# A change to a kernel

A Trainium2 kernel in raw Bass. Each change is traced through the code before it is run; then its result is given, and at the end why.

## The inputs

From the reference program:

~~~python
kernel_name = 'mk_prb_d2_jaxref_r8_79e052'
~~~

The reference program's inputs, by name, type and shape:

~~~text
L0_attn_x: float32 [2, 1024, 256]
L0_attn_A_log: float32 [256, 16]
L0_attn_D_param: float32 [256]
L0_attn_x_proj_w: float32 [160, 256]
L0_attn_dt_proj_w: float32 [256, 128]
L0_attn_dt_proj_b: float32 [256]
L0_ffn_router_w: float32 [8, 256]
L0_ffn_gate_w: float32 [8, 176, 256]
L0_ffn_up_w: float32 [8, 176, 256]
L0_ffn_down_w: float32 [8, 256, 176]
L1_attn_wq_sem: float32 [256, 1024]
L1_attn_wk_sem: float32 [256, 1024]
L1_attn_wq_geo: float32 [256, 1024]
L1_attn_wk_geo: float32 [256, 1024]
L1_attn_wv: float32 [256, 2048]
L1_attn_wo: float32 [2048, 256]
L1_attn_gate_logit: float32 [16]
L1_ffn_gate_w: float32 [60, 256]
L1_ffn_shared_gate_w: float32 [1, 256]
L1_ffn_w13: float32 [60, 352, 256]
L1_ffn_w2: float32 [60, 256, 176]
L1_ffn_se_gate_up_w: float32 [1408, 256]
L1_ffn_se_down_w: float32 [256, 704]
~~~

## The kernel

This version passes the check below. Parts that the changes do not touch are left out, as marked.

~~~python
from contextlib import ExitStack
import numpy as np
import concourse.bass as bass
from concourse import mybir
F32 = mybir.dt.float32
F32R = mybir.dt.float32r
BF16 = mybir.dt.bfloat16
I32 = mybir.dt.int32
U32 = mybir.dt.uint32
ALU = mybir.AluOpType
ACT = mybir.ActivationFunctionType
AX = mybir.AxisListType
P = 128
BATCH, SEQ, D = 2, 1024, 256
T = BATCH * SEQ
NT = T // P
DC = D // P
NG = 4
GT = NT // NG
# ... lines 20 to 25 left out
INNER = 176
IC = INNER // 2
K1 = 4
SHARED_H = 704
SHC = -(-SHARED_H // P)
# ... lines 31 to 33 left out
RING = 4
ZERO_ROWS = 1024
GU_BANK, DN_BANK = (5, 3), (7, 2)
HEADS, QK = 16, 64
# ... lines 38 to 43 left out
def log1p_quadratics():
    z = (np.cos(np.pi * (np.arange(200) + 0.5) / 200) + 1) / 2
    f = np.log1p(z) / z
    p = np.polynomial.Chebyshev.fit(z, f, 8, domain=[0, 1], w=1 / f).convert(kind=np.polynomial.Polynomial)
    roots = [r for r in p.roots() if r.imag > 0]
# ... lines 49 to 55 stand in the diff
            return ctx.enter_context(nc.sbuf_tensor(name, shape, dt))
        def sem(name):
            return ctx.enter_context(nc.semaphore(name))
        def dram(name, shape, dt=F32):
            return nc.dram_tensor(name, shape, dt).ap()
        ps = ctx.enter_context(nc.psum_tensor("ps", [P, 8, 512], F32))
# ... lines 62 to 68 left out
        xr = sb("xr", [P, NT, D])
        xn = sb("xn", [P, NT, D])
        ident = sb("ident", [P, P])
        ident_b = sb("ident_b", [P, P], BF16)
        before = sb("before", [P, P], BF16)
# ... lines 74 to 83 left out
        def sb0(name, shape, dt=F32):
            return base0.enter_context(nc.sbuf_tensor(name, shape, dt))
# ... lines 86 to 178 left out
        shared_memory = {
            'w13r0': hc_flat[:, 0:w13_size].rearrange("p (r c n) -> p r c n", r=RING, c=DC),
            'xs0': hc_flat[:, w13_size:w13_size + RING * D].rearrange("p (r d) -> p r d", r=RING)}
        ring_buffers(R0, 0, lambda name, shape, dt=F32: shared_memory[name] if name in shared_memory else sb0(name, shape, dt))
        base0.close()
        def sbk(name, shape, dt=F32):
            return ctx1.enter_context(nc.sbuf_tensor(name, shape, dt))
# ... lines 186 to 200 stand in the diff
        slot_w = sbk("slot1", [P, K1, NT], U32)
        weight_w = sbk("weight1", [P, NT, 8])
# ... lines 203 to 219 stand in the diff
        fence = sba("fence", [P, 1])
        maskb = sba("maskb", [P, P], BF16)
        over = ExitStack()
# ... lines 223 to 229 stand in the diff
        route_buffers(R1, 1, E1, K1, lambda n, sh, dt=F32: over2.enter_context(nc.sbuf_tensor(n, sh, dt)), E1 + 1,
                            lambda n, sh, dt=F32: kept[n], E1 + 1)
        over2.close()
        att.close()
        over3 = ExitStack()
        def sbm(name, shape, dt=F32):
            return over3.enter_context(nc.sbuf_tensor(name, shape, dt))
        ring_buffers(R1, 1, lambda n, sh, dt=F32: early[n] if n in early else sbm(n, sh, dt))
# ... lines 238 to 289 left out
        s_split = sem("xn1_split")
        s_wraw = sem("head_weights_loaded")
# ... lines 292 to 309 stand in the diff
        s_staged = sem("token_tile_staged")
        s_rot = sem("rotation_added")
        s_qr = sem("qk_rounded")
        s_ql = sem("qk_split")
        s_rinv = sem("sums_inverted")
# ... lines 315 to 317 left out
        R1.shared_added = sem('shared_added')
# ... lines 319 to 329 left out
        def w(eng, s, value):
            if not isinstance(value, int) or value > 0:
                eng.wait_ge(s, value)
        PAIRS = STATES // 2
        def state_pairs(eng, body, after_first=lambda b: None):
# ... lines 335 to 339 left out
        def route_dve(v, r, meanwhile=lambda part: None):
# ... lines 341 to 346 left out
            for c in range(NT // 8):
                cols = ps[:, 4 + c, 0:8 * r.LW].rearrange("p (i e) -> p i e", e=r.LW)
# ... lines 349 to 381 left out
            half = r.E // 2
# ... lines 383 to 396 left out
        def route_pe(pe, r):
            pe.wait_ge(r.m_ready, 1)
            half = r.E // 2
# ... lines 400 to 426 left out
        def tile_steps(eng, r, fn, near_end=None):
# ... lines 428 to 449 left out
        def experts_sp(sp, r, first_tokens=lambda: None, then=lambda: None):
# ... lines 451 to 582 left out
        def shared_splits(g):
            def first():
                g.wait_ge(s_shw, 32)
            def piece(m):
                if m < 2 * DC * 2:
                    sl = (slice(None), m // 4, slice((m % 4) * 352, (m % 4 + 1) * 352))
                    split_piece(g, m, sh_raw13[sl], sh13[0][sl], sh13[1][sl])
                else:
                    sl = (slice(None), slice((m % 2) * 3, (m % 2) * 3 + 3))
                    split_piece(g, m, sh_raw2[sl], sh2[0][sl], sh2[1][sl])
            return [lambda: None, first] + [lambda m=m: piece(m) for m in range(SHARED_SPLITS)]
        def shared_gate_up(pe, n):
            rows, block, j = rows_of(n), n // SHC, n % SHC
            w(pe, s_shh, n - 1)
            for part in range(2):
                cols = slice(part * SHARED_H + j * P, part * SHARED_H + j * P + rows)
# ... lines 599 to 603 left out
        def shared_down(pe, n):
# ... lines 605 to 608 left out
            for tile in range(4):
                bank, cols = total_bank(block, tile)
# ... lines 611 to 636 left out
        def shared_dve(v):
            done = [0]
            def add_results(count):
                for n in range(done[0], min(done[0] + count, NT * K1)):
# ... lines 641 to 645 left out
                    v.scalar_tensor_tensor(xr[:, i, :], R1.got[:, n % 4, :], R1.weight[:, i, k:k + 1], xr[:, i, :],
                                           ALU.mult, ALU.add).then_inc(R1.added, 1)
                    done[0] = n + 1
            added_blocks = [0]
            def add_block(block):
                v.wait_ge(s_shdn, SHC * (block + 1))
                w(v, R1.added, done[0])
                for tile in range(4):
                    i = 4 * block + tile
                    bank, cols = total_bank(block, tile)
                    v.scalar_tensor_tensor(xr[:, i, :], ps[:, bank, cols], R1.weight[:, i, K1:K1 + 1], xr[:, i, :],
                                           ALU.mult, ALU.add).then_inc(R1.shared_added, 1)
                added_blocks[0] = block + 1
            for n in range(UNITS):
# ... lines 660 to 662 left out
                v.scalar_tensor_tensor(sh_ga[0:rows, n % 2], sh_th[0:rows, n % 2], 1.0, ps[0:rows, gate, :], ALU.add, ALU.mult).then_inc(s_shg, 1)
                v.wait_ge(s_shg, n + 1)
                w(v, s_shhr, n - 1)
                v.scalar_tensor_tensor(sh_h[0:rows, n % 2], sh_ga[0:rows, n % 2], 0.5, ps[0:rows, up, :], ALU.mult, ALU.mult).then_inc(s_shh, 1)
# ... lines 667 to 670 left out
                v.tensor_tensor(sh_hl[0:rows, n % 3], sh_h[0:rows, n % 2], sh_hr[0:rows, n % 3].bitcast(F32), ALU.subtract).then_inc(s_shhl, 1)
                if n >= SHC and n % SHC == 2:
                    add_block(n // SHC - 1)
# ... lines 674 to 699 stand in the diff
            return pe.matmul(out_ap, a_r, b_l, start=False, stop=stop)
        def att_pe(pe):
            def scores(it, qt, buf):
                w(pe, s_exp, 8 * it + qt - 1)
                if qt == 4:
                    w(pe, s_ql, 4 * it + 4)
                if qt == 8:
                    w(pe, s_ql, 4 * it + 6)
                qn = qt % 8
                bank = 2 * (qt % 2)
                for c in range(0, qn + 1, 4):
                    cols = min(4, qn + 1 - c) * P
                    o = ps[:, bank + c // 4, 0:cols]
                    qs = slice(qn * P, (qn + 1) * P)
                    ks = slice(c * P, c * P + cols)
                    last = three(pe, o, qkr[:, buf, 0, qs], qkl[:, buf, 0, qs], qkr[:, buf, 1, ks], qkl[:, buf, 1, ks],
                                 True, qn // 4 != c // 4)
# ... lines 717 to 855 stand in the diff
            act.wait_ge(s_w1, 3)
# ... lines 857 to 883 stand in the diff
            v.tensor_tensor(soft, R1.logit[:, :, 0:E1], top0.to_broadcast([P, NT, E1]), ALU.subtract).then_inc(s_w1, 1)
            v.tensor_tensor(R1.weight[:, :, 0:K1], R1.top[:, :, 0:K1], top0.to_broadcast([P, NT, K1]), ALU.subtract).then_inc(s_w1, 1)
            v.memset(R1.weight[:, :, K1:], 0.0).then_inc(s_w1, 1)
            v.wait_ge(s_w1a, 3)
            v.tensor_reduce(R1.weight[:, :, 5], soft, AX.X, ALU.add).then_inc(s_w1, 1)
            v.tensor_scalar(R1.weight[:, :, K1], R1.weight[:, :, K1], 1.0, None, ALU.add).then_inc(s_w1, 1)
            v.wait_ge(s_w1, 5)
            v.reciprocal(R1.weight[:, :, K1:6], R1.weight[:, :, K1:6]).then_inc(s_w1, 1)
            v.wait_ge(s_w1, 6)
# ... lines 893 to 1014 stand in the diff
                    g.indirect_dma_start(R1.slots, bass.IndirectOffsetOnAxis(ap=slot_cols[:, k:k + 1], axis=0),
                                         staged[:], None).then_inc(R1.scattered, 16)
                g.wait_ge(R1.scattered, 32 * it + 32)
# ... lines 1018 to 1033 stand in the diff
            for g in range(NG):
                sp.dma_start(xr[:, g * GT:(g + 1) * GT, :],
                             x_in[g * GT * P:(g + 1) * GT * P, :].rearrange("(i p) d -> p i d", p=P)).then_inc(s_x[g], 16)
# ... lines 1037 to 1042 left out
            def c_row(b, j):
                for q in range(2):
                    it = 2 * j + q
                    w(sp, s_hc, 2 * it - 2)
                    sp.dma_start(crow[:, q, :], c_rows[bass.ds(it - b * STATES, 1), b * SEQ:(b + 1) * SEQ]
                                 .to_broadcast([P, SEQ])).then_inc(s_crow[q], 16)
            state_pairs(sp, c_row)
            route_sp(sp, R0)
            sp.wait_ge(s_ysum, 2 * BATCH * STATES)
# ... lines 1052 to 1054 left out
            sp.dma_start(rw1[:], router1).then_inc(s_par1, 16)
            sp.dma_start(rope_t[:], rope).then_inc(s_par1, 16)
            sp.dma_start(gsc[:, 0, :], gate_logit.to_broadcast([P, HEADS])).then_inc(s_par1, 16)
            sp.dma_start(gsc[:, 1, :], gate_logit.to_broadcast([P, HEADS])).then_inc(s_par1, 16)
            att_sp(sp)
            route_sp(sp, R1)
            def attention_over():
# ... lines 1062 to 1069 stand in the diff
            for q in range(NG):
                sp.wait_ge(R1.shared_added, (q + 1) * GT)
                sp.wait_ge(R1.added, (q + 1) * GT * K1)
                sp.dma_start(out[q * GT * P:(q + 1) * GT * P, :].rearrange("(i p) d -> p i d", p=P),
                             xr[:, q * GT:(q + 1) * GT, :]).then_inc(s_out, 16)
# ... lines 1075 to 1080 left out
        def _(g):
# ... lines 1082 to 1105 left out
            def weigh(b, j):
                for q in range(2):
                    it = 2 * j + q
                    g.wait_ge(s_crow[q], 16 * (j + 1))
                    for c in range(DC):
                        g.wait_ge(s_scan, 2 * it + c + 1)
                        w(g, s_ysum, 2 * it + c - 3)
                        g.tensor_tensor(hc[:, q, c], state[:, q, c], crow[:, q], ALU.mult).then_inc(s_hc, 1)
# ... lines 1114 to 1123 left out
            g.wait_ge(s_xn, 2 * NG)
            g.affine_select(out=maskb[:], in_=zero_b[:], compare_op=ALU.is_ge, fill=-1e9, base=0,
# ... lines 1126 to 1131 stand in the diff
        @block.vector
        def _(v):
            def ln(layer):
                def statistics(q):
                    sl = slice(q * GT, (q + 1) * GT)
# ... lines 1137 to 1150 left out
                    v.tensor_scalar(stat[:, 0, sl], mean_var[:, sl, 1], EPS, None, ALU.add).then_inc(s_var, 1)
# ... lines 1152 to 1174 left out
            for p in range(BATCH * DC):
                b, c = p // DC, p % DC
                cols = slice(b * SEQ, (b + 1) * SEQ)
# ... lines 1178 to 1231 left out
            for i in range(NT // 2):
                v.wait_ge(s_yT_ps, i + 1)
                v.tensor_tensor(xr[:, 2 * i:2 * i + 2, :], xr[:, 2 * i:2 * i + 2, :],
                                ps[:, i % 2, :].rearrange("p (a d) -> p a d", a=2), ALU.add).then_inc(s_yadd, 1)
# ... lines 1236 to 1239 left out
            for q in range(NG):
                sl = slice(q * 512, (q + 1) * 512)
                v.wait_ge(s_xnT1, q + 1)
                v.tensor_copy(xnr[:, :, sl], xnT1[:, :, sl]).then_inc(s_split, 1)
                v.wait_ge(s_split, 2 * q + 1)
                v.tensor_tensor(xnl[:, :, sl], xnT1[:, :, sl], xnr[:, :, sl].bitcast(F32), ALU.subtract).then_inc(s_split, 1)
# ... lines 1246 to 1251 left out
            gstep(v.tensor_scalar(gsc[:], gsc[:], 1.0, None, ALU.add))
            gstep(v.reciprocal(gsc[:], gsc[:]))
# ... lines 1254 to 1261 stand in the diff
        def _(act):
            act.dma_start(xpw[:], xproj).then_inc(s_par, 16)
# ... lines 1264 to 1271 left out
            for q in range(NG + 1):
# ... lines 1273 to 1277 left out
                if q:
                    act.wait_ge(s_xd, q)
                    act.copy(dtT[:, (q - 1) * 512:q * 512], ps[:, 4 + (q - 1) % 2, :]).then_inc(s_xdc, 1)
# ... lines 1281 to 1328 left out
        def _(pe):
# ... lines 1330 to 1373 left out
            def delta_rows(b):
                pe.wait_ge(s_delta, DC * (b + 1))
                for k in range(TB // 2):
# ... lines 1377 to 1380 left out
                    for a in range(2):
                        for c in range(DC):
                            t0 = (2 * n + a) * P
# ... lines 1384 to 1456 left out
def layouts(v):
# ... lines 1458 to 1463 left out
    def w2_of(w):
        return c(w.transpose(0, 2, 1).reshape(-1, 2, IC, D).transpose(0, 2, 1, 3))
    shared2 = np.concatenate([v['L1_ffn_se_down_w'].T, np.zeros((SHC * P - SHARED_H, D), np.float32)])
    shared2 = c(shared2.reshape(SHC, P, D).transpose(1, 0, 2))
    def heads(w, n):
# ... lines 1469 to 1475 stand in the diff
    cos, sin = np.cos(ang).astype(np.float32), np.sin(ang).astype(np.float32)
    rope = np.stack([np.concatenate([np.ones((QK, SEQ), np.float32), cos, cos]),
                     np.concatenate([np.zeros((QK, SEQ), np.float32), -sin, sin])], axis=1)
    return {
        'x': c(v['L0_attn_x'].reshape(T, D)), 'a_log': feat(v['L0_attn_A_log']), 'd_param': c(v['L0_attn_D_param'].reshape(DC, P).T),
        'xproj': feat(np.concatenate([v['L0_attn_x_proj_w'], v['L0_ffn_router_w']]).T), 'dtproj': c(v['L0_attn_dt_proj_w'].T), 'dt_bias': c(v['L0_attn_dt_proj_b'].reshape(DC, P).T),
        'w13_0': w13_of(v['L0_ffn_gate_w'], v['L0_ffn_up_w']), 'w2_0': w2_of(v['L0_ffn_down_w']),
# ... lines 1483 to 1489 stand in the diff
    import concourse.bacc as _bacc
    from concourse.bass_utils import run_bass_kernel_spmd as _run
# ... lines 1492 to 1500 left out
~~~

## The check

Each version is built for the chip and then run in the instruction-level simulator with its race detector on. The run must end, and the outputs must be finite and agree with the reference within bounds. A version can fail by a data race, a semaphore race, a deadlock, NaN or inf, wrong values, a read of memory that it has not written, or a refusal by the build. The simulator fills memory that was never written with NaN and refuses most reads of bytes that still belong to an earlier tile. The race detector takes semaphore waits and drains, with what follows from them, as order. Queue order serves between TensorE's matmuls and transposes, except in the row-tile case below; on another engine it does not order a compute instruction's write after an earlier compute instruction's read, whatever the distance. It also counts as data races, when nothing orders them, two engines on one PSUM bank and 32-partition quadrant, reads included; two matmuls from different row tiles of one tiling mode into one bank and quadrant; and two Pool instructions in which different Q7 cores both read or both write the same 16 partitions, the cores being counted from each operand's start partition. A wait on an engine's compute instruction covers its earlier compute instructions. Most reads of SBUF or PSUM bytes last written under another tensor's name are refused, padding included.

## Change 1, to the kernel above

~~~diff
--- before.py
+++ after.py
@@ -49,7 +49,7 @@
     assert len(roots) == 4
     return float(p.coef[-1]), [float(-r.real) for r in roots], [float(r.imag ** 2) for r in roots]
 def build(nc, x_in, a_log, d_param, xproj, dtproj, dt_bias, w13_0, w2_0,
-          router1, w13_1, w2_1, shared13, shared2, wqkv, wo_h, gate_logit, rope, out):
+          router1, w13_1, w2_1, shared13, shared2, wqk, wv_pairs, wo_h, gate_logit, rope, out):
     ctx = ExitStack()
     with ctx:
         def sb(name, shape, dt=F32):
@@ -186,15 +186,13 @@
         ctx1 = ExitStack()
         xnr = sbk("xnr", [P, DC, T], F32R)
         xnl = sbk("xnl", [P, DC, T], F32R)
-        xnT1 = sbk("xnT1", [P, DC, T])
         gsc = sbk("gsc", [P, 2, HEADS])
         rowsum = sbk("rowsum", [P, 2, 8])
         rinv = sbk("rinv", [P, 2, 8])
         negmax = sbk("negmax", [P, 2, 8])
         rw1 = sbk("rw1", [P, DC, E1 + 1])
         t1 = sbk("t1", [P, 2, 512])
-        early = {"w13r1": sbk("w13r1", [P, RING, DC, 2 * INNER]), "w2r1": sbk("w2r1", [IC, RING, 2, D]),
-                 "xs1": t1[:].rearrange("p a (b d) -> p (a b) d", d=D)}
+        early = {"w13r1": sbk("w13r1", [P, RING, DC, 2 * INNER]), "xs1": t1[:].rearrange("p a (b d) -> p (a b) d", d=D)}
         att = ExitStack()
         def sba(name, shape, dt=F32):
             return att.enter_context(nc.sbuf_tensor(name, shape, dt))
@@ -203,17 +201,23 @@
         ecoli_w = sbk("ecoli1", [P, 1], I32)
         etab_w = sbk("etabrow1", [1, 192], I32)
         kept = {"slot1": slot_w, "weight1": weight_w, "ecoli1": ecoli_w, "etabrow1": etab_w}
-        wraw = sba("wraw", [P, 3, DC, P])
-        wr = sba("wr", [P, 2, DC, P], F32R)
-        wl = sba("wl", [P, 2, DC, P], F32R)
-        wv = sba("wv", [P, DC, P])
-        woraw = sba("woraw", [P, D])
-        wo = sba("wo", [P, D])
-        rope_t = sba("rope_t", [P, 2, SEQ])
+        until_heads = ExitStack()
+        xnT1 = until_heads.enter_context(nc.sbuf_tensor("xnT1", [P, DC, T], F32))
+        until_heads.close()
         qkr = sba("qkr", [P, 2, 2, SEQ], F32R)
         qkl = sba("qkl", [P, 2, 2, SEQ], F32R)
-        v = sba("v", [P, 2, 8, P])
-        ot = sba("ot", [P, 512])
+        wraw = sba("wraw", [P, 2, DC, P])
+        wr = sba("wr", [P, 2, 2, DC, P], F32R)
+        wl = sba("wl", [P, 2, 2, DC, P], F32R)
+        wvraw = sba("wvraw", [P, DC, 2 * P])
+        wvr = sba("wvr", [P, DC, 2 * P], F32R)
+        wvl = sba("wvl", [P, DC, 2 * P], F32R)
+        woraw = sba("woraw", [P, D])
+        wor = sba("wor", [P, 2, D], F32R)
+        wol = sba("wol", [P, 2, D], F32R)
+        rope_t = sba("rope_t", [P, 2, SEQ])
+        otr = sba("otr", [P, 2 * P], F32R)
+        otl = sba("otl", [P, 2 * P], F32R)
         sw = sba("sw", [P, 2, 512])
         slot_cols = sba("slot_cols", [P, 2], U32)
         staged = sba("staged", [P, D])
@@ -223,7 +227,10 @@
         def sbo(name, shape, dt=F32):
             return over.enter_context(nc.sbuf_tensor(name, shape, dt))
         pb = sbo("pb", [P, 2, SEQ])
-        pt = [sbo("pt0", [P, 4, 512]), sbo("pt1", [P, 8, 512])]
+        vr = sbo("vr", [P, 8, 2 * P], F32R)
+        vl = sbo("vl", [P, 8, 2 * P], F32R)
+        ptr = [sbo("ptr0", [P, 6, 2 * P], F32R), sbo("ptr1", [P, 8, 2 * P], F32R)]
+        ptl = [sbo("ptl0", [P, 6, 2 * P], F32R), sbo("ptl1", [P, 8, 2 * P], F32R)]
         over.close()
         over2 = ExitStack()
         R1 = Route(TILES1, sorted1, result1, etab1, w13_1, w2_1, TILES1, E1)
@@ -292,18 +299,24 @@
         s_wsc = sem("head_weights_scaled")
         s_ws = sem("head_weights_split")
         s_wor = sem("wo_loaded")
-        s_wos = sem("wo_copied")
+        s_wos = sem("wo_split")
         s_rnd = sem("weights_rounded")
+        s_wvraw = sem("value_weights_loaded")
+        s_wvr = sem("value_weights_rounded")
+        s_wvs = sem("value_weights_split")
+        s_wor2 = sem("wo_rounded")
         s_S = sem("scores_ready")
         s_max = sem("max_ready")
         s_exp = sem("exp_ready")
         s_T = sem("probs_transposed")
-        s_pr = sem("probs_copied")
-        s_pl = sem("second_probs_copied")
+        s_pr = sem("probs_rounded")
+        s_pl = sem("probs_split")
         s_b6 = sem("bank6_filled")
+        s_otr = sem("output_rounded")
         s_e6 = sem("bank6_taken")
         s_b7 = sem("bank7_filled")
-        s_a7 = sem("bank7_rounded")
+        s_a7 = sem("bank7_swapped")
+        s_vr = sem("values_rounded")
         s_e7 = sem("bank7_taken")
         s_t2 = sem("rotated")
         s_cols = sem("slot_columns_copied")
@@ -674,26 +687,41 @@
             add_results(NT * K1)
             add_block(SHB - 1)
         ITS = BATCH * HEADS
+        PAIRS_H = HEADS // 2
         def chunk_of(qt):
             return qt if qt < 4 else 4 + 2 * (qt - 4)
         def chunks(qt):
             return [(chunk_of(qt) + j // 4, j, min(j + 4, qt + 1)) for j in range(0, qt + 1, 4)]
         CHUNKS = 12
-        def use7(it, n):
-            return 5 + 5 * it + n + 1
-        OUT1, W2, W3, OUT0, W0, W1, VHALF = range(7)
-        def use6(it, n):
-            return 7 * it + n - 1 if not (isinstance(it, int) and it == ITS) else 7 * it + n - 2
+        def output_fill(it, g):
+            return 8 * it + 2 * g + 1
+        def project_fill(it, g):
+            return 8 * it + 2 * g + 2
+        V01, V23, Q0, K0, V45, Q1, K1_, V67 = range(8)
+        def first_fill(pair, n):
+            return 4 + 12 * pair + n + 1
+        def second_fill(pair, p):
+            return 4 + 12 * pair + 8 + p + 1
+        PIECE = {2: 0, 3: 1, 5: 2, 6: 3}
+        VALUE = {0: 0, 1: 1, 4: 2, 7: 3}
+        def piece_fill(pair, hh, p):
+            return second_fill(pair, p) if hh else first_fill(pair, (Q0, K0, Q1, K1_)[p])
+        def value_fill(pair, m):
+            return first_fill(pair, (V01, V23, V45, V67)[m])
+        ALL_OUTPUTS = 8 * ITS
+        ALL_BANK7 = 4 + 12 * (ITS // 2) - 4
         def heads_loop(eng, body):
-            for b in range(BATCH):
-                body(0, b, False)
-            with eng.Fori(1, HEADS - 1) as h:
-                for b in range(BATCH):
-                    body(h, b, False)
-            for b in range(BATCH):
-                body(HEADS - 1, b, b == BATCH - 1)
+            def four(hp, ends):
+                for c in range(4):
+                    body(hp, c, ends and c == 3)
+            four(0, False)
+            with eng.Fori(1, PAIRS_H - 1) as hp:
+                four(hp, False)
+            four(PAIRS_H - 1, True)
         def first(it):
             return isinstance(it, int) and it == 0
+        def last_pair(hp):
+            return isinstance(hp, int) and hp == PAIRS_H - 1
         def three(pe, out_ap, a_r, a_l, b_r, b_l, start, stop):
             pe.matmul(out_ap, a_r, b_r, start=start, stop=False)
             pe.matmul(out_ap, a_l, b_r, start=False, stop=False)
@@ -717,139 +745,121 @@
                     if qn // 4 == c // 4:
                         last = pe.matmul(ps[:, bank + c // 4, (qn - c) * P:(qn - c + 1) * P], ident_b[:], maskb[:], start=False, stop=True)
                 last.then_inc(s_S, 1)
-            def piece(p, target_b, count):
-                w(pe, s_e7, count - 1)
+            def piece(p, target_b, slot, fill):
+                w(pe, s_e7, fill - 1)
                 which, half = p % 2, p // 2
                 sl = slice(target_b * SEQ + half * 512, target_b * SEQ + half * 512 + 512)
                 for c in range(DC):
-                    last = three(pe, ps[:, 7, :], wr[:, which, c], wl[:, which, c], xnr[:, c, sl], xnl[:, c, sl], c == 0, c == DC - 1)
+                    last = three(pe, ps[:, 7, :], wr[:, slot, which, c], wl[:, slot, which, c], xnr[:, c, sl], xnl[:, c, sl], c == 0, c == DC - 1)
                 last.then_inc(s_b7, 1)
-            def v_half(half, bank, target_b, s_fill):
-                for i in range(4):
-                    t0 = target_b * SEQ + (half * 4 + i) * P
+            def values(m, b, fill):
+                pe.wait_ge(s_e7, fill - 1)
+                for a in range(2):
+                    t0 = b * SEQ + (2 * m + a) * P
+                    o = ps[:, 7, a * 2 * P:(a + 1) * 2 * P]
                     for c in range(DC):
-                        last = pe.matmul(ps[:, bank, i * P:(i + 1) * P], xnT1[:, c, t0:t0 + P], wv[:, c], start=c == 0, stop=c == DC - 1)
-                last.then_inc(s_fill, 1)
+                        last = three(pe, o, xnr[:, c, t0:t0 + P], xnl[:, c, t0:t0 + P], wvr[:, c], wvl[:, c], c == 0, c == DC - 1)
+                last.then_inc(s_b7, 1)
             def transposes(it, qt):
                 w(pe, s_exp, 8 * it + qt + 1)
                 for ci, j0, j1 in chunks(qt):
-                    if j0 == 4 and qt > 4:
-                        pe.wait_ge(s_pl, 4 * it + qt - 4)
-                    elif j0 == 4:
-                        pe.wait_ge(s_pr, 8 * it + 4)
-                    elif qt == 1:
-                        w(pe, s_pl, 4 * it)
-                    elif qt >= 5 or qt == 0:
-                        w(pe, s_pr, 8 * it + qt)
-                    else:
-                        w(pe, s_pr, 8 * it + qt - 1)
+                    w(pe, s_pl, CHUNKS * it + ci - 1)
                     for j in range(j0, j1):
                         last = pe.transpose(ps[:, 4 + ci % 2, (j - j0) * P:(j - j0 + 1) * P], pb[:, qt % 2, j * P:(j + 1) * P], ident[:])
                     last.then_inc(s_T, 1)
-            def output(g, buf, keys):
-                for j in keys:
-                    c0 = max(0, j - 4 * g) * P
-                    last = pe.matmul(ps[:, 6, c0:512], v[:, buf, j], pt[g][:, j, c0:512], start=j == 0, stop=j == 4 * g + 3)
-                if keys[-1] == 4 * g + 3:
-                    last.then_inc(s_b6, 1)
-            def project_out(which, count):
-                w(pe, s_e6, count - 1)
+            def output(it, g, hh):
+                w(pe, s_e6, output_fill(it, g) - 1)
+                pe.wait_ge(s_pl, CHUNKS * it + (2, 4, 8, 12)[g])
+                hd = slice(hh * P, (hh + 1) * P)
+                for j in range(2 * g + 2):
+                    c0 = P if j == 2 * g + 1 else 0
+                    last = three(pe, ps[:, 6, c0:2 * P], vr[:, j, hd], vl[:, j, hd], ptr[g % 2][:, j, c0:2 * P], ptl[g % 2][:, j, c0:2 * P],
+                                 j == 0, j == 2 * g + 1)
+                last.then_inc(s_b6, 1)
+            def project_out(it, g, slot):
+                pe.wait_ge(s_e6, project_fill(it, g) - 1)
                 for a in range(2):
-                    sl = slice((2 * (which % 2) + a) * P, (2 * (which % 2) + a + 1) * P)
-                    last = pe.matmul(ps[:, 6, a * D:(a + 1) * D], ot[:, sl], wo[:], start=True, stop=True)
+                    sl = slice(a * P, (a + 1) * P)
+                    last = three(pe, ps[:, 6, a * D:(a + 1) * D], otr[:, sl], otl[:, sl], wor[:, slot], wol[:, slot], True, True)
                 last.then_inc(s_b6, 1)
-            def output1(it, b, part):
-                if part == 0:
-                    w(pe, s_e6, use6(it, OUT1) - 1)
-                    pe.wait_ge(s_pr, 8 * it)
-                    pe.wait_ge(s_pl, 4 * it)
-                output(1, 1 - b, (range(0, 3), range(3, 8))[part])
             pe.wait_ge(s_split, 2 * NG)
             pe.wait_ge(s_ws, 1)
             for p in range(2):
-                piece(p, 0, p + 1)
+                piece(p, 0, 0, p + 1)
             route_pe(pe, R1)
             for p in range(2, 4):
-                piece(p, 0, p + 1)
-            pe.wait_ge(s_e7, 4)
+                piece(p, 0, 0, p + 1)
             pe.wait_ge(R1.slots_ready, 1)
-            v_half(1, 6, 0, s_b6)
-            v_half(0, 7, 0, s_b7)
             pe.wait_ge(s_mask, 1)
             pe.wait_ge(s_ql, 4)
             scores(0, 0, 0)
             scores(0, 1, 0)
-            def body(h, b, last):
-                it = 2 * h + b
+            def body(hp, c, last):
+                it, pair = 4 * hp + c, 2 * hp + c // 2
+                b, hh = c // 2, c % 2
+                next_b = ((c + 1) % 4) // 2
                 for qt in range(8):
                     transposes(it, qt)
                     if qt < 6:
-                        scores(it, qt + 2, b)
+                        scores(it, qt + 2, hh)
                     elif not last:
-                        scores(it, qt + 2, 1 - b)
-                    if qt in (0, 1) and not first(it):
-                        output1(it, b, qt)
-                    if qt in (2, 3, 5, 6) and not last:
-                        if qt == 2 and b == BATCH - 1:
-                            pe.wait_ge(s_ws, h + 2)
-                        p = {2: 0, 3: 1, 5: 2, 6: 3}[qt]
-                        piece(p, 1 - b, use7(it, p))
-                    if qt in (2, 3) and not first(it):
-                        project_out(qt, use6(it, W2 if qt == 2 else W3))
-                    if qt == 4:
-                        w(pe, s_e7, use7(it - 1, 4))
-                        w(pe, s_e6, use6(it, OUT0) - 1)
-                        pe.wait_ge(s_pr, 8 * it + 4)
-                        output(0, b, range(0, 4))
-                    if qt in (5, 6):
-                        if qt == 5 and b == 0:
-                            pe.wait_ge(s_wos, h + 1)
-                        project_out(qt - 5, use6(it, W0 if qt == 5 else W1))
-                    if qt == 7 and not last:
-                        pe.wait_ge(s_e6, use6(it, VHALF) - 1)
-                        v_half(1, 6, 1 - b, s_b6)
-                        pe.wait_ge(s_e7, use7(it, 4) - 1)
-                        v_half(0, 7, 1 - b, s_b7)
+                        scores(it, qt + 2, 1 - hh)
+                    if qt == 0 and not first(it):
+                        output(it - 1, 3, 1 - hh)
+                    if qt == 1 and not first(it):
+                        project_out(it - 1, 3, 1 - hh)
+                    if qt in (2, 4, 6):
+                        output(it, qt // 2 - 1, hh)
+                    if qt in (3, 5, 7):
+                        if qt == 3 and b == 0:
+                            pe.wait_ge(s_wos, 2 * hp + hh + 1)
+                        project_out(it, qt // 2 - 1, hh)
+                    if qt in VALUE and hh == 0:
+                        if qt == 0 and b == 0:
+                            pe.wait_ge(s_wvs, hp + 1)
+                        values(VALUE[qt], b, value_fill(pair, VALUE[qt]))
+                    if qt in PIECE and not last:
+                        p = PIECE[qt]
+                        if qt == 2 and next_b == 0:
+                            pe.wait_ge(s_ws, 2 * hp + c // 3 * 2 + (1 - hh) + 1)
+                        piece(p, next_b, 1 - hh, piece_fill(pair, hh, p))
             heads_loop(pe, body)
-            for part in range(2):
-                output1(ITS, 0, part)
-            for which, n in ((2, W2), (3, W3)):
-                project_out(which, use6(ITS, n))
+            output(ITS - 1, 3, 1)
+            project_out(ITS - 1, 3, 1)
         def att_act(act):
             def probs(it, qt):
-                act.wait_ge(s_T, CHUNKS * it + chunk_of(qt) + 1)
-                if qt == 0:
-                    w(act, s_b6, use6(it - 1, OUT0))
-                if qt == 4:
-                    w(act, s_b6, use6(it, OUT1))
-                g, j1 = qt // 4, min(4, qt + 1)
-                cols = slice((qt % 4) * P, (qt % 4 + 1) * P)
-                act.copy(pt[g][:, 0:j1, cols], ps[:, 4 + chunk_of(qt) % 2, 0:j1 * P].rearrange("p (j q) -> p j q", q=P)).then_inc(s_pr, 1)
-            def exp_tile(it, qt, b):
+                for ci, j0, j1 in chunks(qt):
+                    act.wait_ge(s_T, CHUNKS * it + ci + 1)
+                    g = qt // 2
+                    if qt % 2 == 0 and j0 == 0:
+                        w(act, s_b6, output_fill(it, g - 2) if g >= 2 else output_fill(it - 1, g + 2))
+                    cols = slice((qt % 2) * P, (qt % 2 + 1) * P)
+                    act.copy(ptr[g % 2][:, j0:j1, cols], ps[:, 4 + ci % 2, 0:(j1 - j0) * P].rearrange("p (j q) -> p j q", q=P)).then_inc(s_pr, 1)
+            def exp_tile(it, qt, par):
                 w(act, s_max, 8 * it + qt + 1)
                 if qt >= 2:
                     act.wait_ge(s_T, CHUNKS * it + chunk_of(qt - 2) + len(chunks(qt - 2)))
                 else:
                     w(act, s_T, CHUNKS * it - (2, 0)[qt])
-                qn, par = qt % 8, b if qt < 8 else 1 - b
+                qn, par = qt % 8, par if qt < 8 else 1 - par
                 cols = (qn + 1) * P
                 bank = 2 * (qt % 2)
                 act.activation(pb[:, qt % 2, 0:cols], ps[:, bank:bank + 2, :].rearrange("p a n -> p (a n)")[:, 0:cols], ACT.Exp,
                                bias=negmax[:, par, qn:qn + 1], accum_out=rowsum[:, par, qn:qn + 1]).then_inc(s_exp, 1)
-            def swap(n, p, count):
-                act.wait_ge(s_b7, count)
+            def swap(n, p, fill):
+                act.wait_ge(s_b7, fill)
                 w(act, s_rot, n - 1)
                 act.copy(sw[64:96, p % 2, :], ps[96:128, 7, :])
                 act.copy(sw[96:128, p % 2, :], ps[64:96, 7, :]).then_inc(s_a7, 1)
             def rounded(n, p, buf):
                 act.wait_ge(s_rot, n + 1)
                 act.copy(qkr[:, buf, p % 2, (p // 2) * 512:(p // 2 + 1) * 512], t1[:, p % 2, :]).then_inc(s_qr, 1)
-            def v_first(buf, count):
-                act.wait_ge(s_b7, count)
-                act.copy(v[:, buf, 0:4, :].rearrange("p i d -> p (i d)"), ps[:, 7, :]).then_inc(s_e7, 1)
-            def output1(it):
-                act.wait_ge(s_b6, use6(it, OUT1))
-                act.copy(ot[:], ps[:, 6, :]).then_inc(s_e6, 1)
+            def values(m, fill):
+                act.wait_ge(s_b7, fill)
+                act.copy(vr[:, 2 * m:2 * m + 2, :].rearrange("p i d -> p (i d)"), ps[:, 7, :]).then_inc(s_vr, 1)
+            def output(it, g):
+                act.wait_ge(s_b6, output_fill(it, g))
+                act.copy(otr[:], ps[:, 6, 0:2 * P]).then_inc(s_otr, 1)
             for p in range(4):
                 swap(p, p, p + 1)
                 rounded(p, p, 0)
@@ -857,27 +867,28 @@
             act.activation(R1.rank[:], R1.rank[:], ACT.Exp).then_inc(s_w1a, 1)
             act.activation(R1.weight[:, :, 0:K1], R1.weight[:, :, 0:K1], ACT.Exp).then_inc(s_w1a, 1)
             act.activation(R1.weight[:, :, K1], R1.logit[:, :, E1], ACT.Exp, scale=-1.0).then_inc(s_w1a, 1)
-            v_first(0, 5)
             exp_tile(0, 0, 0)
-            def body(h, b, last):
-                it = 2 * h + b
+            def body(hp, c, last):
+                it, pair, hh = 4 * hp + c, 2 * hp + c // 2, c % 2
                 n0 = 4 * (it + 1)
                 for qt in range(8):
+                    if qt < 7 or not last:
+                        exp_tile(it, qt + 1, hh)
                     probs(it, qt)
-                    if qt < 7 or not last:
-                        exp_tile(it, qt + 1, b)
-                    if qt == 1 and not first(it):
-                        output1(it)
-                    if qt in (2, 3, 5, 6) and not last:
-                        p = {2: 0, 3: 1, 5: 2, 6: 3}[qt]
-                        swap(n0 + p, p, use7(it, p))
+                    if qt == 0 and not first(it):
+                        output(it - 1, 3)
+                    if qt in (2, 4, 6):
+                        output(it, qt // 2 - 1)
+                    if qt in VALUE and hh == 0:
+                        values(VALUE[qt], value_fill(pair, VALUE[qt]))
+                    if qt in PIECE and not last:
+                        p = PIECE[qt]
+                        swap(n0 + p, p, piece_fill(pair, hh, p))
                     if qt in (3, 4, 6, 7) and not last:
                         p = {3: 0, 4: 1, 6: 2, 7: 3}[qt]
-                        rounded(n0 + p, p, 1 - b)
-                    if qt == 7 and not last:
-                        v_first(1 - b, use7(it, 4))
+                        rounded(n0 + p, p, 1 - hh)
             heads_loop(act, body)
-            output1(ITS)
+            output(ITS - 1, 3)
         def weights1(v):
             soft = R1.rank[:].rearrange("p e i -> p (e i)").rearrange("p (i e) -> p i e", e=E1)
             top0 = R1.top[:, :, 0:1]
@@ -893,122 +904,145 @@
             v.tensor_tensor(R1.weight[:, :, 0:K1], R1.weight[:, :, 0:K1], R1.weight[:, :, 5:6].to_broadcast([P, NT, K1]), ALU.mult).then_inc(s_w1, 1)
             v.wait_ge(s_w1, 7)
         def att_dve(dve):
-            def max_tile(it, qt, b):
-                qn, par = qt % 8, b if qt < 8 else 1 - b
+            def max_tile(it, qt, par):
+                qn, par = qt % 8, par if qt < 8 else 1 - par
                 cols = (qn + 1) * P
                 bank = 2 * (qt % 2)
                 dve.wait_ge(s_S, 8 * it + qt + 1)
                 dve.tensor_reduce(negmax[:, par, qn:qn + 1], ps[:, bank:bank + 2, :].rearrange("p a n -> p (a n)")[:, 0:cols], AX.X, ALU.max,
                                   negate=True).then_inc(s_max, 1)
             def probs(it, qt):
-                dve.wait_ge(s_T, CHUNKS * it + chunk_of(qt) + 2)
-                cols = slice((qt % 4) * P, (qt % 4 + 1) * P)
-                if qt == 4:
-                    w(dve, s_b6, use6(it, OUT1))
-                dve.tensor_copy(pt[1][:, 4:qt + 1, cols], ps[:, 5, 0:(qt - 3) * P].rearrange("p (j q) -> p j q", q=P)).then_inc(s_pl, 1)
+                for ci, j0, j1 in chunks(qt):
+                    dve.wait_ge(s_pr, CHUNKS * it + ci + 1)
+                    g = qt // 2
+                    o = (slice(None), slice(j0, j1), slice((qt % 2) * P, (qt % 2 + 1) * P))
+                    dve.tensor_tensor(ptl[g % 2][o], ps[:, 4 + ci % 2, 0:(j1 - j0) * P].rearrange("p (j q) -> p j q", q=P),
+                                      ptr[g % 2][o].bitcast(F32), ALU.subtract).then_inc(s_pl, 1)
             def turned(n, p):
                 dve.wait_ge(s_a7, n + 1)
                 w(dve, s_ql, n - 1)
                 dve.tensor_tensor(t1[:, p % 2, :], ps[:, 7, :], rope_t[:, 0, (p // 2) * 512:(p // 2 + 1) * 512], ALU.mult).then_inc(s_e7, 1)
-            def rest(n, p, buf):
-                dve.wait_ge(s_qr, n + 1)
-                o = (slice(None), buf, p % 2, slice((p // 2) * 512, (p // 2 + 1) * 512))
-                dve.tensor_tensor(qkl[o], t1[:, p % 2, :], qkr[o].bitcast(F32), ALU.subtract).then_inc(s_ql, 1)
-            def v_second(buf, count):
-                dve.wait_ge(s_b6, count)
-                dve.tensor_copy(v[:, buf, 4:8, :].rearrange("p i d -> p (i d)"), ps[:, 6, :]).then_inc(s_e6, 1)
-            def add_out(which, b_out, count):
-                dve.wait_ge(s_b6, count)
+            def values(m, n):
+                dve.wait_ge(s_vr, n)
+                o = vr[:, 2 * m:2 * m + 2, :].rearrange("p i d -> p (i d)")
+                dve.tensor_tensor(vl[:, 2 * m:2 * m + 2, :].rearrange("p i d -> p (i d)"), ps[:, 7, :], o.bitcast(F32), ALU.subtract).then_inc(s_e7, 1)
+            def output(it, g):
+                dve.wait_ge(s_otr, 4 * it + g + 1)
+                dve.tensor_tensor(otl[:], ps[:, 6, 0:2 * P], otr[:].bitcast(F32), ALU.subtract).then_inc(s_e6, 1)
+            def add_out(it, g, b_out, par):
+                dve.wait_ge(s_b6, project_fill(it, g))
                 for a in range(2):
-                    qn = 2 * which + a
+                    qn = 2 * g + a
                     i = b_out * 8 + qn
-                    last = dve.scalar_tensor_tensor(xr[:, i, :], ps[:, 6, a * D:(a + 1) * D], rinv[:, b_out, qn:qn + 1], xr[:, i, :], ALU.mult, ALU.add)
+                    last = dve.scalar_tensor_tensor(xr[:, i, :], ps[:, 6, a * D:(a + 1) * D], rinv[:, par, qn:qn + 1], xr[:, i, :], ALU.mult, ALU.add)
                 last.then_inc(s_e6, 1)
-            def invert(it, g, b):
+            def invert(it, g, par):
                 dve.wait_ge(s_exp, 8 * it + 4 * g + 4)
-                dve.reciprocal(rinv[:, b, 4 * g:4 * g + 4], rowsum[:, b, 4 * g:4 * g + 4]).then_inc(s_rinv, 1)
+                dve.reciprocal(rinv[:, par, 4 * g:4 * g + 4], rowsum[:, par, 4 * g:4 * g + 4]).then_inc(s_rinv, 1)
                 dve.wait_ge(s_rinv, 2 * it + g + 1)
-            def split(h):
+            def split_qk(h, slot):
                 dve.wait_ge(s_wraw, (h + 1) * 16)
                 for part in range(2):
                     sl = slice(part * QK, (part + 1) * QK)
                     last = dve.tensor_scalar(wraw[:, 0, :, sl], wraw[:, 0, :, sl], gsc[:, part, bass.ds(h, 1)], None, ALU.mult)
                 last.then_inc(s_wsc, 1)
-                dve.tensor_copy(wv[:], wraw[:, 2])
                 dve.wait_ge(s_wsc, h + 1)
-                dve.tensor_copy(wr[:], wraw[:, 0:2]).then_inc(s_rnd, 1)
+                dve.tensor_copy(wr[:, slot], wraw[:]).then_inc(s_rnd, 1)
                 dve.wait_ge(s_rnd, h + 1)
-                dve.tensor_tensor(wl[:], wraw[:, 0:2], wr[:].bitcast(F32), ALU.subtract).then_inc(s_ws, 1)
+                dve.tensor_tensor(wl[:, slot], wraw[:], wr[:, slot].bitcast(F32), ALU.subtract).then_inc(s_ws, 1)
+            def split_values(hp):
+                dve.wait_ge(s_wvraw, (hp + 1) * 16)
+                dve.tensor_copy(wvr[:], wvraw[:]).then_inc(s_wvr, 1)
+                dve.wait_ge(s_wvr, hp + 1)
+                dve.tensor_tensor(wvl[:], wvraw[:], wvr[:].bitcast(F32), ALU.subtract).then_inc(s_wvs, 1)
+            def split_wo(h, slot):
+                dve.wait_ge(s_wor, (h + 1) * 16)
+                dve.tensor_copy(wor[:, slot], woraw[:]).then_inc(s_wor2, 1)
+                dve.wait_ge(s_wor2, h + 1)
+                dve.tensor_tensor(wol[:, slot], woraw[:], wor[:, slot].bitcast(F32), ALU.subtract).then_inc(s_wos, 1)
             def meanwhile(part):
                 if part < 4:
                     turned(part, part)
-                if 0 < part < 5:
-                    rest(part - 1, part - 1, 0)
-            split(0)
+            split_qk(0, 0)
+            split_values(0)
+            split_wo(0, 0)
             dve.memset(R1.ecmp[:], 1.0)
             route_dve(dve, R1, meanwhile)
             weights1(dve)
-            v_second(0, 1)
+            split_qk(1, 1)
+            split_wo(1, 1)
             max_tile(0, 0, 0)
-            def body(h, b, last):
-                it = 2 * h + b
+            def body(hp, c, last):
+                it, pair = 4 * hp + c, 2 * hp + c // 2
+                b, hh = c // 2, c % 2
+                prev_b = ((c + 3) % 4) // 2
                 n0 = 4 * (it + 1)
                 for qt in range(8):
                     if qt < 7 or not last:
-                        max_tile(it, qt + 1, b)
-                    if qt >= 4:
-                        probs(it, qt)
+                        max_tile(it, qt + 1, hh)
+                    probs(it, qt)
                     if qt == 0 and not first(it):
-                        rest(n0 - 1, 3, b)
-                    if qt in (4, 5, 7) and not last:
-                        p = {4: 0, 5: 1, 7: 2}[qt]
-                        rest(n0 + p, p, 1 - b)
-                    if qt == 6:
-                        add_out(1, b, use6(it, W1))
-                    if qt in (2, 3, 5, 6) and not last:
-                        p = {2: 0, 3: 1, 5: 2, 6: 3}[qt]
+                        output(it - 1, 3)
+                    if qt == 1 and not first(it):
+                        add_out(it - 1, 3, prev_b, 1 - hh)
+                    if qt in (2, 4, 6):
+                        output(it, qt // 2 - 1)
+                    if qt in (3, 7):
+                        invert(it, qt // 7, hh)
+                    if qt in (3, 5, 7):
+                        add_out(it, qt // 2 - 1, b, hh)
+                    if qt in VALUE and hh == 0:
+                        values(VALUE[qt], 4 * pair + VALUE[qt] + 1)
+                    if qt in PIECE and not last:
+                        p = PIECE[qt]
                         turned(n0 + p, p)
-                    if qt in (2, 3) and not first(it):
-                        add_out(qt, 1 - b, use6(it, W2 if qt == 2 else W3))
-                    if qt == 5:
-                        add_out(0, b, use6(it, W0))
-                    if qt == 0 and b == 1 and not (isinstance(h, int) and h == HEADS - 1):
-                        dve.wait_ge(s_b7, use7(it - 1, 4))
-                        split(h + 1)
-                    if qt in (4, 7):
-                        invert(it, qt // 7, b)
-                    if qt == 4 and b == 0:
-                        dve.wait_ge(s_wor, (h + 1) * 16)
-                        dve.tensor_copy(wo[:], woraw[:]).then_inc(s_wos, 1)
-                    if qt == 4:
-                        dve.wait_ge(s_b6, use6(it, OUT0))
-                        dve.tensor_copy(ot[:], ps[:, 6, :]).then_inc(s_e6, 1)
-                    if qt == 7 and not last:
-                        v_second(1 - b, use6(it, VHALF))
+                    if qt == 1 and c == 2 and not last_pair(hp):
+                        dve.wait_ge(s_b7, piece_fill(pair - 1, 1, 3))
+                        split_qk(2 * hp + 2, 0)
+                    if qt == 1 and c == 3 and not last_pair(hp):
+                        dve.wait_ge(s_b7, first_fill(pair, V67))
+                        split_qk(2 * hp + 3, 1)
+                        split_values(hp + 1)
+                    if qt == 4 and c == 3 and not last_pair(hp):
+                        dve.wait_ge(s_b6, project_fill(it - 1, 3))
+                        split_wo(2 * hp + 2, 0)
+                    if qt == 4 and c == 0 and not first(it):
+                        dve.wait_ge(s_b6, project_fill(it - 1, 3))
+                        split_wo(2 * hp + 1, 1)
             heads_loop(dve, body)
-            for which, n in ((2, W2), (3, W3)):
-                add_out(which, 1, use6(ITS, n))
+            output(ITS - 1, 3)
+            add_out(ITS - 1, 3, 1, 1)
         def att_pool(g):
-            def rotate(it, p):
+            def rotate(it, p, fill):
                 n = 4 * it + p
+                w(g, s_ql, n if p == 0 else n - 1)
                 g.wait_ge(s_a7, n + 1)
                 g.tensor_tensor(sw[64:128, p % 2, :], sw[64:128, p % 2, :], rope_t[64:128, 1, (p // 2) * 512:(p // 2 + 1) * 512], ALU.mult).then_inc(s_t2, 1)
                 g.wait_ge(s_t2, n + 1)
-                g.wait_ge(s_e7, 5 * it + p + 1)
+                g.wait_ge(s_e7, fill)
                 g.tensor_tensor(t1[64:128, p % 2, :], t1[64:128, p % 2, :], sw[64:128, p % 2, :], ALU.add).then_inc(s_rot, 1)
+            def rest(it, p, buf):
+                g.wait_ge(s_rot, 4 * it + min(p + 2, 4))
+                g.wait_ge(s_qr, 4 * it + p + 1)
+                o = (slice(None), buf, p % 2, slice((p // 2) * 512, (p // 2 + 1) * 512))
+                g.tensor_tensor(qkl[o], t1[:, p % 2, :], qkr[o].bitcast(F32), ALU.subtract).then_inc(s_ql, 1)
             g.wait_ge(s_par1, 64)
             for p in range(4):
-                rotate(0, p)
+                rotate(0, p, p + 1)
+                if p:
+                    rest(0, p - 1, 0)
+            rest(0, 3, 0)
             g.wait_ge(R1.zeroed, 16 * R1.zero_dmas)
             g.wait_ge(R1.slots_ready, 1)
-            def body(h, b, last):
-                it = 2 * h + b
+            def body(hp, c, last):
+                it = 4 * hp + c
+                tile, part = 2 * hp + c // 2, c % 2
                 g.wait_ge(s_rot, 4 * it + 4)
                 g.tensor_tensor(fence[:], iota_p[:], iota_p[:], ALU.add).then_inc(s_cols, 1)
-                g.tensor_copy(slot_cols[:].unsqueeze(2), R1.slot[:, 2 * b:2 * b + 2, bass.ds(h, 1)]).then_inc(s_cols, 1)
-                if b == 0:
-                    g.tensor_copy(staged[:], xn[:, bass.ds(h, 1), :].rearrange("p o d -> p (o d)")).then_inc(s_staged, 1)
-                    g.wait_ge(s_staged, h + 1)
+                g.tensor_copy(slot_cols[:].unsqueeze(2), R1.slot[:, 2 * part:2 * part + 2, bass.ds(tile, 1)]).then_inc(s_cols, 1)
+                if part == 0:
+                    g.tensor_copy(staged[:], xn[:, bass.ds(tile, 1), :].rearrange("p o d -> p (o d)")).then_inc(s_staged, 1)
+                    g.wait_ge(s_staged, tile + 1)
                 g.wait_ge(s_cols, 3 * it + 2)
                 g.tensor_tensor(fence[:], iota_p[:], iota_p[:], ALU.add).then_inc(s_cols, 1)
                 for k in range(2):
@@ -1018,16 +1052,32 @@
                 g.wait_ge(s_cols, 3 * it + 3)
                 if not last:
                     for p in range(4):
-                        rotate(it + 1, p)
+                        rotate(it + 1, p, piece_fill(2 * hp + c // 2, c % 2, p))
+                        if p:
+                            rest(it + 1, p - 1, 1 - c % 2)
+                    rest(it + 1, 3, 1 - c % 2)
             heads_loop(g, body)
         def att_sp(sp):
-            sp.dma_start(wraw[:], wqkv[0]).then_inc(s_wraw, 16)
-            sp.dma_start(woraw[:], wo_h[0]).then_inc(s_wor, 16)
-            with sp.Fori(1, HEADS) as h:
-                sp.wait_ge(s_ws, h)
-                sp.dma_start(wraw[:], wqkv[bass.ds(h, 1)].rearrange("o p a c n -> (o p) a c n")).then_inc(s_wraw, 16)
-                sp.wait_ge(s_wos, h)
+            def load_qk(h):
+                w(sp, s_ws, h)
+                sp.dma_start(wraw[:], wqk[bass.ds(h, 1)].rearrange("o p a c n -> (o p) a c n")).then_inc(s_wraw, 16)
+            def load_values(hp):
+                w(sp, s_wvs, hp)
+                sp.dma_start(wvraw[:], wv_pairs[bass.ds(hp, 1)].rearrange("o p c n -> (o p) c n")).then_inc(s_wvraw, 16)
+            def load_wo(h):
+                w(sp, s_wos, h)
                 sp.dma_start(woraw[:], wo_h[bass.ds(h, 1)].rearrange("o p n -> (o p) n")).then_inc(s_wor, 16)
+            load_qk(0)
+            load_values(0)
+            load_wo(0)
+            load_qk(1)
+            load_wo(1)
+            with sp.Fori(0, PAIRS_H - 1) as hp:
+                load_qk(2 * hp + 2)
+                load_qk(2 * hp + 3)
+                load_values(hp + 1)
+                load_wo(2 * hp + 2)
+                load_wo(2 * hp + 3)
         block = ctx.enter_context(nc.Block())
         @block.sync
         def _(sp):
@@ -1062,8 +1112,8 @@
                 sp.wait_ge(s_ql, 4 * ITS)
                 sp.wait_ge(R1.scattered, 16 * NT * K1)
             def attention_weights_over():
-                sp.wait_ge(s_e6, use6(ITS, W3))
-                sp.wait_ge(s_e7, use7(ITS - 2, 4))
+                sp.wait_ge(s_e6, ALL_OUTPUTS)
+                sp.wait_ge(s_e7, ALL_BANK7)
                 sp.dma_start(sh_raw13[:], shared13).then_inc(s_shw, 16)
                 sp.dma_start(sh_raw2[:], shared2).then_inc(s_shw, 16)
             experts_sp(sp, R1, attention_over, attention_weights_over)
@@ -1126,6 +1176,7 @@
                             pattern=[[-1, P]], channel_multiplier=1).then_inc(s_mask, 1)
             g.wait_ge(s_mask, 1)
             att_pool(g)
+            g.wait_ge(s_e6, ALL_OUTPUTS)
             experts_pool(g, R1, shared_splits(g))
             gather_pool(g, R1, range(NT))
         N_CONST = 10
@@ -1254,8 +1305,8 @@
             gstep(v.tensor_scalar(gsc[:, 1, :], gsc[:, 1, :], -1.0, 1.0, ALU.mult, ALU.add))
             gstep(v.tensor_scalar(gsc[:], gsc[:], QK ** -0.5, None, ALU.mult))
             att_dve(v)
-            v.wait_ge(s_e6, use6(ITS, W3))
-            v.wait_ge(s_e7, use7(ITS - 2, 4))
+            v.wait_ge(s_e6, ALL_OUTPUTS)
+            v.wait_ge(s_e7, ALL_BANK7)
             experts_dve(v, R1)
             shared_dve(v)
         @block.scalar
@@ -1469,7 +1520,7 @@
         return w.reshape(DC, P, HEADS, n).transpose(2, 1, 0, 3)
     q = np.concatenate([heads(v['L1_attn_wq_sem'], QK), heads(v['L1_attn_wq_geo'], QK)], axis=3)
     k = np.concatenate([heads(v['L1_attn_wk_sem'], QK), heads(v['L1_attn_wk_geo'], QK)], axis=3)
-    wv = heads(v['L1_attn_wv'], P)
+    wv = v['L1_attn_wv'].reshape(DC, P, HEADS // 2, 2 * P).transpose(2, 1, 0, 3)
     half = QK // 2
     inv = (1.0 / 10000.0 ** (np.arange(half, dtype=np.float32) / np.float32(half))).astype(np.float32)
     ang = inv[:, None] * np.arange(SEQ, dtype=np.float32)[None]
@@ -1483,7 +1534,7 @@
         'router1': feat(np.concatenate([v['L1_ffn_gate_w'], v['L1_ffn_shared_gate_w']]).T),
         'w13_1': w13_of(v['L1_ffn_w13'][:, :INNER], v['L1_ffn_w13'][:, INNER:]), 'w2_1': w2_of(v['L1_ffn_w2']),
         'shared13': feat(v['L1_ffn_se_gate_up_w'].T), 'shared2': shared2,
-        'wqkv': c(np.stack([q, k, wv], axis=2)), 'wo_h': c(v['L1_attn_wo'].reshape(HEADS, P, D)),
+        'wqk': c(np.stack([q, k], axis=2)), 'wv_pairs': c(wv), 'wo_h': c(v['L1_attn_wo'].reshape(HEADS, P, D)),
         'gate_logit': c(v['L1_attn_gate_logit'].reshape(1, HEADS)), 'rope': c(rope),
     }
 def kernel(**inputs):
~~~

### Trace

1. Hunks in order.
 - Signature: `wqkv` becomes `wqk` and `wv_pairs`.
 - `xnT1` moves to `until_heads`, closed before `qkr` is allocated; `w2r1` leaves `early`.
 - New `wr/wl` with two slots, `wvraw/wvr/wvl`, `wor/wol`, `otr/otl`; in `over`, `vr/vl` and `ptr/ptl`.
 - New semaphores `s_wvraw`, `s_wvr`, `s_wvs`, `s_wor2`, `s_otr`, `s_vr`.
 - Fill numbering for banks 6 and 7 is rewritten, and the loop runs over head pairs with c = 0..3.
 - PE: `piece` with a slot, `values`, `transposes`, `output`, `project_out`.
 - ACT: two-chunk `probs`, `values`, `output`.
 - DVE: remainders, `split_qk`, `split_values`, `split_wo`.
 - Pool: `rest` moves there. SP: new loads. Tail waits use `ALL_OUTPUTS` and `ALL_BANK7`; Pool gains a wait; the host layout changes.

2. Space, bytes per partition. `xnT1` overlay -16384; early `w2r1` -8192; `wraw` -1024; `wr`+`wl` +4096; value weights +5120; wo +3072; `v` -8192; `ot` against `otr/otl` 0; `over` goes from 24576 to 8192+8192+2·(6144+8192)=45056, +20480. The net is about -1024 at the attention peak, so growth gives no refusal.

3. Does `qkr` overwrite `xnT1` while it is read? Both are 16384 bytes at one place. ACT `rounded` follows `s_rot`, which follows `s_b7` from a piece, and PE takes pieces after `pe.wait_ge(s_split, 2 * NG)`, so the DVE splits are done. Value matmuls now read `xnr/xnl`. The router's own reads of `xnT1` stand in omitted lines. The printed readers are closed.

4. `w2r1` now lies over attention bytes. Pool gets `g.wait_ge(s_e6, ALL_OUTPUTS)`; the issuing lines of its loads are left out, so nothing is concluded there.

5. Bank 7 numbering. The prelude makes fills 1..4. For hh=0, PE's order over qt 0..7 is V01, V23, Q0, K0, V45, Q1, K1_, V67, which is `first_fill` n=0..7. For hh=1 four pieces follow, fills 9..12 of the pair. Pair 0 ends at 16. Sixteen pairs without the final four pieces give 4+192-4=192, equal to `ALL_BANK7`. The counts agree.

6. Bank 6 numbering. Iteration 0: output g=0 is fill 1 at qt 2, project is fill 2 at qt 3, then 3, 4, 5, 6; g=3 gives 7 and 8 at the next qt 0 and 1. The total is 8·32, equal to `ALL_OUTPUTS`. Each PE fill waits for the previous `s_e6`; ACT reads, then DVE reads behind `s_otr`, so there is no bank conflict.

7. Can banks 4 and 5 hang? PE chunk ci waits `CHUNKS * it + ci - 1` on `s_pl`. For qt=4, ci=4 needs 3 and ci=5 needs 4; DVE's `probs(0,3)` gives 4 before its later qt 3 waits. `add_out(0,0)` needs `s_b6` 2, which PE issues at its qt 3, needing `s_e6` 1 from DVE at qt 2. It advances.

8. Weight slots. c=1 uses slot 0 for batch 1 of head 2hp, c=3 needs head 2hp+2. DVE overwrites slot 0 at c=2 after `piece_fill(pair - 1, 1, 3)`; PE at c=3 waits `s_ws` 2hp+3. Slot 1 is rewritten after V67 of c=2, and PE at the next c=0 waits 2(hp+1)+2. `split_wo` for slot 1 waits `project_fill(it - 1, 3)`. SP's loads each wait for the preceding split. Closed.

9. Pool `rest` reads all 128 partitions of `t1` while `rotate` uses 64..127, so core numbers differ. `rest` waits `4 * it + min(p + 2, 4)` on `s_rot`; the next `rotate` waits `n - 1` on `s_ql`, or `n` at p = 0. Both directions have a semaphore.

10. `ptr/ptl` reuse: ACT waits `output_fill(it, g - 2)` or `output_fill(it - 1, g + 2)` at each even qt; DVE follows through `s_pr`. PE reads after `s_pl` at 2, 4, 8, 12, the right ends of qt 1, 3, 5, 7. Closed.

11. Are `vr` and `vl` complete when PE's `output` reads them? `output` waits only for `s_e6` and `s_pl`; look first for an earlier `s_e7` wait that covers each value chunk. Take it=0, hh=0.
 - g=0 at qt 2 reads j 0..1 from V01, fill 5. `values` at qt 1 waits `s_e7` 5. Covered.
 - g=1 at qt 4 reads j up to 3, from V23, fill 6. The piece at qt 2 waits 6. Covered.
 - g=2 at qt 6 reads j up to 5, from V45, fill 9. The piece at qt 5 waits 9. Covered.
 - g=3 runs at it=1, qt 0, and reads j 0..7, so also `vr[:, 6:8]` and `vl[:, 6:8]` from V67, fill 12. PE's next `s_e7` wait is the piece at it=1, qt 2, behind that output.

12. Does another wait cover fill 12? PE's sequence after `values(3)` at qt 7 is `transposes(1,0)`: `s_exp` 9 and `s_pl` 11; `scores(1,2)`: `s_exp` 9; `output(0,3,0)`: `s_e6` 6 and `s_pl` 12.
 DVE at it=0, qt 7 runs `max_tile(0,8)`, `probs(0,7)` (making `s_pl` 12), `invert`, `add_out(0, 2, ...)` (making `s_e6` 6), and only then `values(3)`, which writes `vl[:, 6:8]`.
 ACT at qt 7 runs `exp_tile(0,8)` (`s_exp` 9), `probs(0,7)`, then `values(3)`, which writes `vr[:, 6:8]`.
 Every awaited value comes from an instruction in front of the two writes. A wait on an engine's compute instruction covers its earlier compute instructions, never later ones. The Trainium skill's architecture overview says engines run in parallel and meet only through semaphores.

13. Does the value reach PE another way? `s_vr` is awaited only by DVE. `s_ql` is awaited by PE at scores qt 4 and 8, not between V67 and this output. The PE queue orders the V67 matmuls, not the ACT copy or the DVE subtraction. The suspicion stands: PE's reads of `vr`/`vl` chunks 6 and 7 are unordered against ACT and DVE. It recurs at each odd it.

14. Would this show as a read of unwritten bytes instead? Before j=6 PE issues a transpose, the scores of tile 2 and six other value chunks, 18 matmuls in fp32r form. The copy and subtraction of 512 columns probably land before then, so the data would likely be right, and the missing order is what gets reported.

15. Weighing. Counts, slots and space close; `w2r1` timing is hidden. The unordered read of `vr[:, 6:8]` and `vl[:, 6:8]` in `output(it - 1, 3, 1 - hh)` exists on every schedule from the first pair. The forecast is a data race, with an unwritten read as the lesser possibility.

Verdict before the run: it fails with a data race (chance of passing: 5 in 100).

### Result

The version failed with a data race.

~~~text
RaceCondition: Single-core race (core 0)
READ(vr) without proper synchronization with prior op WRITE(vr) which is Activation instruction #511, but this READ is only synchronized with Activation instructions through #510.
Prior Instruction I-6529 : ACT TensorCopy wait:S[bank7_filled]>=12 out=[dt.float32r@vr_set+1536:[[2048, 128], [1, 512]]] in=[dt.float32@ps_set+3584:[[4096, 128], [1, 512]]]  update:S[values_rounded]++1
Current Instruction I-9316 :  PE Matmult out=[dt.float32@ps_set+3072:[[4096, 128], [1, 256]]] in=[dt.float32r@ptr1_set+1536:[[2048, 128], [1, 256]], dt.float32r@vr_set+1536:[[2048, 128], [1, 128]]] start_tensor_calc=False stop_tensor_calc=False tile_size=(128, 128) tile_position=(0, 0) 
~~~

## Trying a fix

Steps 11 to 13 found it: Activation #511 writes `vr` chunks 6 and 7 after `bank7_filled` 12, and PE's I-9316 reads chunk 6 from `ptr1`. PE needs `s_e7` at `value_fill(pair, 3)` before that output; DVE's increment there covers `vr` through `s_vr`, and `vl`.

~~~diff
--- before.py
+++ after.py
@@ -806,4 +806,6 @@
                         scores(it, qt + 2, 1 - hh)
                     if qt == 0 and not first(it):
+                        if hh == 1:
+                            pe.wait_ge(s_e7, value_fill(pair, 3))
                         output(it - 1, 3, 1 - hh)
                     if qt == 1 and not first(it):
~~~

In pair 0 the wait asks for 12, exactly the V67 count, and needs no later PE fill, so it cannot deadlock. The second head's outputs, the tail included, stand behind it in PE's queue. At even iterations it is not needed, since the same pair's wait already came. The main risk is a hidden second fault: `w2r1` now lies over attention bytes and the lines that load it are left out. Chance of passing: 73 in 100.

The patched version passed the check.

The run confirms that the one wait closes the race and that nothing hidden behind it fails the check; the patched version was not run on a chip. It is a cure: PE's fourth output of the pair's first head now follows both V67 writes. The wait holds that output, and what stands behind it in PE's queue, until both writes are done. In the message, I-9316 reads chunk 6 of `vr`; `ptr1` is its other operand. No other printed place needs the same mend.

## Why change 1 failed

The rule that decides the case comes with the check: a wait on an engine's compute instruction covers its earlier compute instructions, never later ones. A count made in front of a write therefore says nothing of that write.

Before the change, `v` was filled one iteration ahead. PE waited `w(pe, s_e7, use7(it - 1, 4))` before `output(0, ...)`, which covered ACT's half. Inside the loop the wait `use6(it, OUT1) - 1` on `s_e6` equals the count of the preceding `VHALF` fill, in the tail it is larger, and it covered DVE's half. The change removed both.

A chip is exposed too: the architecture overview says engines synchronize only through semaphores, so stale values can be multiplied (not run).

The trace in hindsight. Steps 11 and 12 decided it. The message confirms the ACT half; the same gap on DVE's `vl` is not named, and the repair's one wait orders both.

Step 2 is false in "`over` goes from 24576 to": with `pb` the figures are 32768 and 53248; the growth of 20480 and the net of -1024 stand.

Steps 3 and 4 rested partly on left-out lines (router readers, the `w2r1` loads); the passing run reports no fault there. Step 14's timing was a guess; the result reports missing order. The totals 192 and 256 recount correctly. The patched version leaves the bank, slot and weight waits of steps 5 to 10 unchanged.

To carry over. When a consumer's waits are replaced by counts from other work, check for each chunk, the last one above all, that some awaited increment is made by that chunk's write, by a later compute instruction or drain of the same engine, or by an engine that has itself waited for the write, as DVE does here through `s_vr`.
